# A change to a kernel

A Trainium2 kernel in raw Bass. Each change is traced through the code before it is run; then its result is given, and at the end why.

## The inputs

From the reference program:

~~~python
kernel_name = 'mk_gnn_resnorm_d2_gnn_r32_9b8321'
~~~

The reference program's inputs, by name, type and shape:

~~~text
x: float32 [3125, 128]
src: int32 [103125]
dst: int32 [103125]
edge_type_8: int32 [103125]
edge_weight: float32 [103125]
L0_gnn_conv_w: float32 [3, 128, 128]
L0_gnn_conv_b: float32 [3, 128]
L0_gnn_lin_w: float32 [128, 512]
L0_gnn_lin_b: float32 [128]
L1_gnn_bases: float32 [4, 128, 128]
L1_gnn_w_comp: float32 [8, 4]
~~~

## The kernel

This version passes the check below. Parts that the changes do not touch are left out, as marked.

~~~python
import concourse.bass as bass
from concourse import mybir
from contextlib import ExitStack
def build_program(nc, x, src, dst, etype, eweight, conv_w, conv_b, lin_w, lin_b, bases, w_comp, out):
    fp32, bf16 = mybir.dt.float32, mybir.dt.bfloat16
    i32, u32 = mybir.dt.int32, mybir.dt.uint32
    ALU = mybir.AluOpType
    ACT = mybir.ActivationFunctionType
    AX = mybir.AxisListType
    ds = bass.ds
    P = 128
    N, D = x.shape
    E = src.shape[0]
    LAYERS = conv_w.shape[0]
    RELS, NB = w_comp.shape
    BLK = 125
    NBLK = N // BLK
    ROWL = E // BLK
    TILES = -(-E // P)
    TPB = 33
    BT = 3
    TB = TPB // BT
    GB = [0, 12, 24, TPB]
    DN = 64
    DH = 16
    SN = N - DN * DH
    NCHK = -(-SN // P)
    LNODES = SN - P * (NCHK - 1)
# ... lines 29 to 36 stand in the diff
    assert NCHK == DH + 1 and DN == 8 * QD and PAIRS == P * PG
    PADN = 4095
    assert N == NBLK * BLK and E == ROWL * BLK and 0 < LNODES <= P
    BW = 5
# ... lines 41 to 46 left out
    NSMP = E // SSTEP // BLK
    GRP = 4
    GN = GRP * BW
    NGRP = -(-(N // BW) // GRP)
    CH = 480
    GPC = CH // GN
    NCH = -(-N // CH)
    LASTG = NGRP - GPC * (NCH - 1)
    CW = [CH] * (NCH - 1) + [N - CH * (NCH - 1)]
    SW = [CH] * (NCH - 1) + [LASTG * GN]
    COFF = [CH * NBLK * c for c in range(NCH)]
# ... lines 58 to 60 left out
    WN = 48
    WBACK = 21
    LO = [P * j // TPB - WBACK for j in range(TPB)]
    MAGIC = 12582912.0
# ... lines 65 to 69 left out
    with ctx:
        def sb(name, shape, dt):
            return ctx.enter_context(nc.sbuf_tensor(name, shape, dt))
        def sem(name):
            return ctx.enter_context(nc.semaphore(name))
        ps = ctx.enter_context(nc.psum_tensor("ps", [P, 8, 512], fp32))
        arena = sb("arena", [P, ADJ], bf16)
# ... lines 77 to 96 left out
        def carve(byte, cols, dt, size):
            return arena[:, byte // 2:(byte + cols * size) // 2].bitcast(dt)
        dstP = carve(0, ROWL, i32, 4)
# ... lines 100 to 102 left out
        swin = carve(13056, UB * SSTEP, i32, 4).rearrange("p (b e) -> p b e", b=UB)
        swinf = carve(16384, UB * SSTEP, fp32, 4).rearrange("p (b e) -> p b e", b=UB)
        EW = UB * WIN
        dwin = carve(20480, EW, i32, 4).rearrange("p (b e) -> p b e", b=UB)
        ewin = carve(25600, EW, i32, 4).rearrange("p (b e) -> p b e", b=UB)
# ... lines 108 to 112 left out
        raws = [carve(72000 + 3584 * a, RAW, dt, 4).rearrange("p (b e) -> p b e", b=7)
                for a, dt in enumerate((i32, i32, i32, fp32))]
        rawf = [carve(86400 + 3584 * a, RAW, fp32, 4).rearrange("p (b e) -> p b e", b=7) for a in range(3)] + [raws[3]]
        edgeT = [carve(97280 + 3328 * a, TILES, dt, 4) for a, dt in enumerate((fp32, u32, fp32, fp32))]
# ... lines 117 to 124 left out
        uflat = arena[:, 50304 // 2:(50304 + 7168 + 16384) // 2]
        sT = [uflat[:, 1280 * a:1280 * (a + 1)] for a in range(2)]
        identb = arena[:, 47616 // 2:47616 // 2 + P]
        totals = carve(47872, 4, fp32, 4)
# ... lines 129 to 136 stand in the diff
        hot = [[uflat[:, 3584 + OHC * (2 * s + a):3584 + OHC * (2 * s + a + 1)].rearrange("p (j v t) -> p j v t", v=P, t=2)
                for a in range(2)] for s in range(SLOTS // 2)]
        iota_v = uflat[:, 2560:2560 + 2 * P].rearrange("p (v t) -> p v t", t=2)
        over = uflat[:, 2560 + 2 * P:2560 + 2 * P + 2 * NGRP].bitcast(fp32)
        above = [arena[:, 74000 // 2 + 500 * s:74000 // 2 + 500 * (s + 1)] for s in range(SLOTS)]
        RB = CH * NBLK * 2
        h_old = [carve(RB * l, N, fp32, 4) for l in range(LAYERS)]
        basesS = carve(12544, NB * D, fp32, 4).rearrange("p (b d) -> p b d", b=NB)
        srcI = carve(14592, TS, u32, 4)
# ... lines 146 to 160 stand in the diff
        carry = carve(118592, NB * P, fp32, 4)
        aggf = carve(120640, NB * P, fp32, 4).rearrange("p (b n) -> p b n", b=NB)
        aggD = carve(122688, NB * DN, fp32, 4).rearrange("p (b n) -> p b n", b=NB)
        bnst = carve(123712, UBT * 8, fp32, 4).rearrange("p (t s) -> p t s", t=UBT)
# ... lines 165 to 169 left out
        idxg = carve(124448, TPB, u32, 4)
        iota_w = carve(124608, CODES, fp32, 4)
# ... lines 172 to 177 left out
        x1rD = dinv_all[:, 0:DH * D].rearrange("p (s d) -> p s d", s=DH)
        hotD = dinv_all[:, DH * D:DH * D + 8 * BLK].rearrange("p (s i v) -> p s i v", s=2, i=4)
        MS = 4
        mov = hT[:, 0:MS * BT * NB * WN].rearrange("p (s i b w) -> p s i b w", s=MS, i=BT, b=NB)
        movD = u[:, :, :, :].rearrange("p s k d -> p (s k d)")[:, 0:2 * 8 * NB * CODES].bitcast(fp32).rearrange("p (s i b w) -> p s i b w", s=2, i=4, b=NB)
        H4 = 12544
        g_h = [carve(H4 * l, N, fp32, 4) for l in range(LAYERS)]
        g_hs = carve(H4 * 3, N, fp32, 4)
        g_iota = carve(H4 * 4, N, fp32, 4)
        g_hot = carve(H4 * 5, N, fp32, 4)
        G0 = H4 * 6
        g_dst, g_src, g_w, g_ty = [carve(G0 + 3328 * a, TILES, dt, 4) for a, dt in enumerate((fp32, u32, fp32, fp32))]
# ... lines 190 to 233 left out
        s_tot = sem("totals_ready")
# ... lines 235 to 244 left out
        s_agg = sem("aggregated")
# ... lines 246 to 261 left out
        s_stl = sem("window_starts_loaded")
        s_wpos = sem("window_starts_known")
        s_wraw = sem("node_windows_loaded")
        s_wflt = sem("node_windows_as_floats")
        s_nid = sem("node_numbers_made")
        s_wjob = sem("node_windows_transposed")
        s_wev = sem("node_windows_copied")
        s_rel = sem("coefficients_of_layer_done")
# ... lines 270 to 295 left out
        s_vch = sem("dve_chain")
# ... lines 297 to 332 left out
        GC = UBT * BLK
        GW = [min(N, GC * (c + 1)) - GC * c for c in range(NUB)]
# ... lines 335 to 352 left out
        def general_pool(pool):
# ... lines 354 to 358 left out
            for p in range(1, PASSES):
# ... lines 360 to 364 left out
                with pool.Fori(0, TILES) as t:
# ... lines 366 to 368 left out
                    nc.gpsimd.indirect_dma_start(out=g_rows[:, :], out_offset=None, in_=table,
                                                 in_offset=bass.IndirectOffsetOnAxis(ap=g_idx1[:, 0:1], axis=0)).then_inc(e_ga[p - 1], 16)
        def general_act(act):
            act.wait_ge(e_mm, TILES + 1)
            for c in range(NUB):
                ins = nc.scalar.activation(dinv_all[:, GC * c:GC * c + GW[c]], ps[:, c, 0:GW[c]], ACT.Sqrt, bias=onesf[:, 0:1])
# ... lines 375 to 382 left out
        def general_dve(dve, link):
# ... lines 384 to 394 left out
            def onehots(p):
                with dve.Fori(0, TILES) as t:
# ... lines 397 to 399 left out
                    if p <= LAYERS:
                        V.tensor_scalar(g_hot[:, :], g_iota[:, :], g_dst[:, ds(t, 1)], None, ALU.is_equal).then_inc(e_hot, 1)
                    else:
                        co = g_coef[:, ds(t, 1), p - 1 - LAYERS]
                        V.tensor_scalar(g_hot[:, :], g_iota[:, :], g_dst[:, ds(t, 1)], co, ALU.is_equal, ALU.mult).then_inc(e_hot, 1)
# ... lines 405 to 409 left out
            for l in range(LAYERS):
                link(V.tensor_copy(g_h[l][:, :], hT[:, :]))
                V.tensor_tensor(g_hs[:, :], hT[:, :], dinv_all[:, :], ALU.mult).then_inc(e_hs, 1)
# ... lines 413 to 419 left out
                for c in range(NUB):
                    w, at = GW[c], GC * c
# ... lines 422 to 424 left out
                    V.tensor_scalar(m, z, bias, 0.0, ALU.add, ALU.min).then_inc(e_min, 1)
# ... lines 426 to 428 left out
                    V.scalar_tensor_tensor(h, m, -1.0, h, ALU.add, ALU.add).then_inc(e_h, 1)
                    dve.wait_ge(e_h, NUB * l + c + 1)
            link(V.tensor_tensor(g_xb[0:BLK], g_xb[0:BLK], g_linb[0:BLK, None, :].broadcast_to([BLK, NBLK, D]), ALU.add))
            def take(n, j, into):
# ... lines 433 to 435 left out
                V.tensor_tensor(o, ps[0:BLK, 7, 0:nb * D].rearrange("p (s d) -> p s d", d=D), o, ALU.add).then_inc(e_lc, 1)
            def norm(r, v):
                for s in range(NBLK):
                    link(V.bn_stats(g_bn[0:BLK, 0:6], v[0:BLK, s, :]))
                    ins = V.bn_aggr(g_mv[0:BLK, s, :], g_bn[0:BLK, 0:6])
                    ins.then_inc(e_var, 1) if s == NBLK - 1 else link(ins)
                dve.wait_ge(e_std, r + 1)
                link(V.reciprocal(g_std[0:BLK, 0:NBLK], g_std[0:BLK, 0:NBLK]))
                for s in range(NBLK):
                    ins = V.tensor_scalar(v[0:BLK, s, :], v[0:BLK, s, :], g_mv[0:BLK, s, 0:1], g_std[0:BLK, s:s + 1], ALU.subtract, ALU.mult)
                    ins.then_inc((e_x1, e_y)[r], 1) if s == NBLK - 1 else link(ins)
# ... lines 447 to 453 left out
            for b in range(NB):
                onehots(1 + LAYERS + b)
                for c in range(NUB):
                    ins = V.tensor_copy(g_hs[:, GC * c:GC * c + GW[c]], ps[:, c, 0:GW[c]])
                    ins.then_inc(e_agg, 1)
# ... lines 459 to 462 left out
        def general_pe(pe):
# ... lines 464 to 507 left out
            for b in range(NB):
# ... lines 509 to 513 left out
                for j in range(NUB):
                    pe.wait_ge(e_lc, NUB * (1 + b) + j)
                    for q, s in enumerate(blocks_of(j)):
# ... lines 517 to 519 left out
        def _(sp):
            sp.dma_start(dstP[0:BLK, :], dst.rearrange("(p t) -> p t", t=ROWL)).then_inc(s_dst, 16)
            for a, arr in enumerate((dst, src, etype, eweight)):
                sp.dma_start(raws[a][:, 0:6, :], arr[0:BIG * P].rearrange("(b p e) -> p b e", p=P, e=P)).then_inc(s_raw[a], 16)
            sp.wait_ge(s_pad, 4)
            for a, arr in enumerate((dst, src, etype, eweight)):
                sp.dma_start(raws[a][0:TAILR - 1, 6, :], arr[BIG * P:E - LEFT].rearrange("(p e) -> p e", e=P)).then_inc(s_raw[a], 16)
                sp.dma_start(raws[a][TAILR - 1:TAILR, 6, 0:LEFT], arr[E - LEFT:E].rearrange("(p e) -> p e", e=LEFT)).then_inc(s_raw[a], 16)
            sp.dma_start(wst, conv_w.rearrange("l o i -> o l i")).then_inc(s_wl, 16)
            sp.dma_start(lst, lin_w).then_inc(s_wl, 16)
            with nc.allow_non_contiguous_dma(reason="three short columns"):
                sp.dma_start(convb[:, :], conv_b.rearrange("l d -> d l")).then_inc(s_wl, 16)
            sp.dma_start(compB[:, :], w_comp.rearrange("(o r) b -> o (r b)", o=1).broadcast_to([P, RELS * NB])).then_inc(s_wl, 16)
# ... lines 533 to 538 left out
            for a, t in enumerate((dlT, edgeT[1], edgeT[2], edgeT[3], edgeT[0])):
                sp.dma_start(edge_d[a], t[:, :]).then_inc(s_edst, 16)
            sp.wait_ge(s_dinvd, 16)
            with nc.allow_non_contiguous_dma(reason="a column per row block"):
# ... lines 543 to 553 stand in the diff
            sp.dma_start(h_old[0], hT[:, :]).then_inc(s_hs, 16)
            A0 = NCH * (LAYERS - 1)
            sp.wait_ge(s_edst, 80)
            sp.dma_start(srcI[:, :], edge_d[1][:, 0:TS]).then_inc(s_back[0], 16)
            sp.dma_start(dl[:, :], edge_d[0][:, 0:TS]).then_inc(s_back[0], 16)
            sp.dma_start(basesS[:, :, :], bases.rearrange("b i o -> i b o")).then_inc(s_back[0], 16)
            sp.dma_start(wE[:, 0:DC], edge_d[3][:, 0:DC]).then_inc(s_back[1], 16)
            sp.dma_start(tyE[:, 0:DC], edge_d[2][:, 0:DC]).then_inc(s_back[1], 16)
# ... lines 562 to 568 stand in the diff
            for j in range(NUB):
                b0, b1 = blocks_of(j)[0], blocks_of(j)[-1] + 1
                sp.wait_ge(s_x1, j + 1)
                sp.dma_start(x1_d[b0 * BLK:b1 * BLK, :].rearrange("(s p) d -> p s d", p=BLK), xb[0:BLK, b0:b1, :]).then_inc(s_x1d, 16)
# ... lines 573 to 576 left out
            with sp.If(covered == 1):
                sp.wait_ge(s_x1d, 16 * NUB)
                sp.dma_start(x1r[:, 0:NCHK - 1, :], x1_d[0:FULL, :].rearrange("(s p) d -> p s d", p=P)).then_inc(s_x1r, 16)
                sp.dma_start(x1r[0:LNODES, NCHK - 1, :], x1_d[FULL:SN, :]).then_inc(s_x1r, 16)
                sp.dma_start(x1rD[0:DN], x1_d[SN:N, :].rearrange("(s p) d -> p s d", p=DN)).then_inc(s_x1r, 16)
                sp.wait_ge(s_y, 1)
                sp.dma_start(out[0:P, :], ystage[:, 0, :]).then_inc(s_out, 16)
                out_w = out[SN:N, :].rearrange("(s p) d -> s p d", p=DN)
                with sp.Fori(1, NCHK - 1) as c:
                    sp.wait_ge(s_dy, c)
                    sp.dma_start(out_w[ds(c - 1, 1), :, :].rearrange("s p d -> (s p) d"), ystageD[0:DN, 0, :]).then_inc(s_dout, 16)
                    sp.wait_ge(s_y, c + 1)
                    sp.dma_start(out_v[ds(c, 1), :, :].rearrange("s p d -> (s p) d"), ystage[:, 0, :]).then_inc(s_out, 16)
                sp.wait_ge(s_dy, DH)
                sp.dma_start(out[N - DN:N, :], ystageD[0:DN, 0, :]).then_inc(s_dout, 16)
                sp.wait_ge(s_y, NCHK)
                sp.dma_start(out[FULL:SN, :], ystage[0:LNODES, 0, :]).then_inc(s_out, 16)
                sp.wait_ge(s_out, 16 * NCHK)
                sp.wait_ge(s_dout, 16 * DH)
# ... lines 596 to 598 left out
        def _(pool):
            for a in range(4):
                nc.gpsimd.memset(raws[a][:, 6, :], PADN if a == 0 else 0).then_inc(s_pad, 1)
            nc.gpsimd.iota(thr[:, :], pattern=[[BW, NBUK]], base=0, channel_multiplier=0, allow_small_or_imprecise_dtypes=True).then_inc(s_iota, 1)
            nc.gpsimd.iota(thr_g[:, :], pattern=[[BW * P, UB]], base=0, channel_multiplier=BW, allow_small_or_imprecise_dtypes=True).then_inc(s_iota, 1)
            nc.gpsimd.iota(iota_f[:, :], pattern=[[1, P]], base=0, channel_multiplier=-1, allow_small_or_imprecise_dtypes=True).then_inc(s_iota, 1)
            nc.gpsimd.iota(iota_v[:, :, :], pattern=[[1, P], [0, 2]], base=0, channel_multiplier=0, allow_small_or_imprecise_dtypes=True).then_inc(s_iota, 1)
            nc.gpsimd.iota(baseT[:, :], pattern=[[P, TILES]], base=0, channel_multiplier=0, allow_small_or_imprecise_dtypes=True).then_inc(s_iota, 1)
# ... lines 607 to 614 left out
            for b in range(UB):
                nc.gpsimd.indirect_dma_start(out=swin[:, b, :], out_offset=None, in_=edges_of[0],
                                             in_offset=bass.IndirectOffsetOnAxis(ap=idx_s[:, b:b + 1], axis=0)).then_inc(s_swin, 16)
            pool.wait_ge(s_idxw, 1)
            for b in range(UB):
                for a, win in enumerate((dwin, ewin)):
                    nc.gpsimd.indirect_dma_start(out=win[:, b, 0:WUSE], out_offset=None, in_=edges_of[a],
                                                 in_offset=bass.IndirectOffsetOnAxis(ap=idx_w[:, b:b + 1], axis=0)).then_inc(s_bwin, 16)
            for t in range(NUB + 1):
                if t < NUB:
# ... lines 625 to 627 left out
                    nc.gpsimd.tensor_tensor(wk, wk, u[0:BLK, b0:b0 + nb, 0, :], ALU.subtract).then_inc(s_r1, 1)
                if t >= 1:
                    b0, nb = blocks_of(t - 1)[0], len(blocks_of(t - 1))
                    pool.wait_ge(s_mid, t)
                    wk = work[0:BLK, (t - 1) % 3, 0:nb * D].rearrange("p (s d) -> p s d", d=D)
# ... lines 633 to 648 stand in the diff
            nc.gpsimd.iota(iota_w[:, :], pattern=[[1, CODES]], base=0, channel_multiplier=0, allow_small_or_imprecise_dtypes=True).then_inc(s_zero, 1)
            nc.gpsimd.memset(carry[:, :], 0.0).then_inc(s_zero, 1)
            pool.wait_ge(s_agg, NCH * (LAYERS - 1) + 6)
            nc.gpsimd.iota(iota_l[:, :], pattern=[[1, BLK]], base=0, channel_multiplier=0, allow_small_or_imprecise_dtypes=True).then_inc(s_zero, 1)
# ... lines 653 to 655 left out
            with pool.If(covered == 1):
                def gathers(c, first, count=TPB):
                    for g in range(sum(1 for a in GB if a < count)):
# ... lines 659 to 662 left out
                        nc.gpsimd.tensor_tensor(fst[:, 12:13], epst[:, 0:1], epst[:, 0:1], ALU.add).then_inc(s_pch, 1)
                        for j in range(GB[g], min(count, GB[g + 1])):
                            nc.gpsimd.indirect_dma_start(out=gat[:, j, :], out_offset=None, in_=x1_d,
                                                         in_offset=bass.IndirectOffsetOnAxis(ap=idxg[:, j:j + 1], axis=0)).then_inc(s_g[j // BT], 16)
# ... lines 667 to 673 left out
        def _(act):
            for a in range(3):
                act.wait_ge(s_raw[a], 48)
                nc.scalar.copy(rawf[a][:, 0:6, :], raws[a][:, 0:6, :]).then_inc(s_rawf, 1)
                nc.scalar.copy(rawf[a][0:TAILR, 6, :], raws[a][0:TAILR, 6, :]).then_inc(s_rawf, 1)
            n = 0
            def take(dest, rows, cols):
                nonlocal n
                act.wait_ge(s_job, n + 1)
                nc.scalar.copy(dest, ps[0:rows, n % 7, 0:cols]).then_inc(s_ev, 1)
# ... lines 684 to 694 left out
            for a in range(2):
                for q in range(3):
# ... lines 697 to 699 left out
                    for bb in range(nb):
                        ins = nc.scalar.copy(o[:, bb, :, :], ps[:, n % 7, 256 * bb:256 * bb + 256].rearrange("p (h g) -> p h g", h=2))
                        if bb == nb - 1:
                            ins.then_inc(s_ev, 1)
                        else:
                            ins.then_inc(s_ach, 1)
                    n += 1
            act.wait_ge(s_edst, 80)
            act.wait_ge(s_tot, 2)
            act.wait_ge(s_const, 6)
            act.wait_ge(s_ev, NJ)
            def write_block(c, i, slot):
# ... lines 712 to 714 left out
                at = i * (2 * GN) + slot * GN
                nc.scalar.copy(region[:, :, at:at + GN], ps[:, 3 + k % SLOTS, 0:GN * NBLK].rearrange("p (n s) -> p s n", s=NBLK), saturate=False).then_inc(s_ach, 1)
                counts = ps[:, 3 + k % SLOTS, 0:GN * NBLK]
                nc.scalar.activation(above[k % SLOTS], counts, ACT.Relu, bias=minus7[:, 0:1], accum_out=over[:, k:k + 1]).then_inc(s_adj, 1)
            def parts(l, t):
                if t < NUB:
                    b0, nb = blocks_of(t)[0], len(blocks_of(t))
                    act.wait_ge(s_uf, NUB * l + t + 1)
                    nc.scalar.copy(u[0:BLK, b0:b0 + nb, 0, :], work[0:BLK, t % 3, 0:nb * D].rearrange("p (s d) -> p s d", d=D)).then_inc(s_hi, 1)
                if 0 < t <= NUB:
                    b0, nb = blocks_of(t - 1)[0], len(blocks_of(t - 1))
                    act.wait_ge(s_r1, NUB * l + t)
                    nc.scalar.copy(u[0:BLK, b0:b0 + nb, 1, :], work[0:BLK, (t - 1) % 3, 0:nb * D].rearrange("p (s d) -> p s d", d=D)).then_inc(s_mid, 1)
            def exps(l, c):
                act.wait_ge(s_rd, 2 * NCH * l + 2 * c + 2)
# ... lines 730 to 735 left out
            for c in range(1, NCH):
# ... lines 737 to 740 left out
                for i in range(1, (GPC if c < NCH - 1 else LASTG) // 2):
                    for slot in range(2):
                        write_block(c, i, slot)
            write_block(NCH - 1, LASTG // 2, 0)
            for c in (NCH - 2, NCH - 1):
                exps(0, c)
# ... lines 747 to 753 stand in the diff
                for c in range(NCH):
                    exps(l, c)
            for j in range(NUB + 1):
# ... lines 757 to 760 left out
                if j > 0:
                    b0, nb = blocks_of(j - 1)[0], len(blocks_of(j - 1))
                    act.wait_ge(s_shift, j)
                    for q in range(b0, b0 + nb):
                        ins = nc.scalar.activation(xb[0:BLK, q, :], xb[0:BLK, q, :], ACT.Identity, bias=shift[0:BLK, q:q + 1], scale=rstd[0:BLK, q:q + 1])
                        ins.then_inc(s_x1, 1) if q == b0 + nb - 1 else ins.then_inc(s_ach, 1)
            act.wait_ge(s_flag, 1)
            covered = act.value_load(flag[0:1, 0:1], min_val=0, max_val=1)
            with act.If(covered == 1):
                act.wait_ge(s_zero, 4)
                nc.scalar.copy(ps[:, 4, 0:CODES], iota_w[:, :]).then_inc(s_iw, 1)
                def onehots(c, k):
                    for i in range(4):
                        ins = nc.scalar.activation(hotD[:, k % 2, i, :], iota_l[:, :], ACT.Abs, bias=nloD[:, ds(c * (4 * QD) + (4 * k + i), 1)])
                        if i == 3:
                            ins.then_inc(s_abs, 1)
                        else:
                            ins.then_inc(s_ach, 1)
                    act.wait_ge(s_abs, c * QD + (k + 1))
                    hq = hotD[:, k % 2, :, :].rearrange("p i v -> p (i v)")
                    nc.scalar.activation(hq, hq, ACT.Relu, bias=onesf[:, 0:1], scale=-1.0).then_inc(s_ho, 1)
# ... lines 782 to 790 stand in the diff
                            ins.then_inc(s_ach, 1)
                def root(c):
                    act.wait_ge(s_fv, c + 1)
                    nc.scalar.activation(fst[:, 8:9], fst[:, 7:8], ACT.Sqrt, bias=epst[:, 0:1]).then_inc(s_fs, 1)
                def root_dense(h):
                    act.wait_ge(s_dv, h + 1)
                    nc.scalar.activation(fstD[0:DN, 8:9], fstD[0:DN, 7:8], ACT.Sqrt, bias=epst[0:DN, 0:1]).then_inc(s_dsq, 1)
                def copy_dense(h):
                    act.wait_ge(s_dp, h + 1)
                    nc.scalar.copy(aggD[:, :, :].rearrange("p b n -> p (b n)"), ps[:, 5, 0:NB * DN]).then_inc(s_da, 1)
                def chunk(c, rank, half, following=True):
                    for k in range(QD):
                        if k == 0 and rank >= 2:
                            act.wait_ge(s_dp, c - 1)
                        evict(c, k, half)
                        if k < QD - 2:
                            onehots(c, k + 2)
                        elif following:
# ... lines 809 to 819 left out
                with act.Fori(1, DH // 2 - 1) as i:
# ... lines 821 to 832 left out
        def _(dve):
            chain = [0]
            def link(ins):
                chain[0] = chain[0] + 1
                ins.then_inc(s_vch, 1)
                dve.wait_ge(s_vch, chain[0])
# ... lines 839 to 871 left out
            V.scalar_tensor_tensor(baseT[:, 0:TS], dlT[:, 0:TS], float(WN), inT[:, 0:TS], ALU.is_lt, ALU.mult,
                                   accum_out=totals[:, 1:2]).then_inc(s_dl, 1)
# ... lines 874 to 880 left out
            V.scalar_tensor_tensor(swf[:, :, :], hif[:, :, :], float(-BLK), swf[:, :, :], ALU.mult, ALU.add).then_inc(s_win, 1)
# ... lines 882 to 884 left out
            V.scalar_tensor_tensor(hif[:, :, :], dwf[:, :, :], float(NBLK), hif[:, :, :], ALU.mult, ALU.add).then_inc(s_win, 1)
# ... lines 886 to 889 left out
            V.tensor_reduce(totals[:, 0:1], deg[:, :, :], AX.XY, ALU.add).then_inc(s_tot, 1)
            dve.wait_ge(s_tot, 1)
# ... lines 892 to 894 left out
            for k in range(1, BW):
                ins = V.tensor_tensor(nstart[:, :, k], nstart[:, :, k - 1], degc[:, :, k - 1], ALU.add)
                if k < BW - 1:
                    link(ins)
                else:
                    ins.then_inc(s_st, 1)
# ... lines 901 to 904 left out
            V.tensor_copy(flagf[:, 0:1], totals[:, 0:1]).then_inc(s_tot, 1)
            BANK0 = [0, 1, 2, 7, 0, 1, 2]
            def onehots(k, pair, first, groups=2):
                if not first:
                    dve.wait_ge(s_blk, k - (SLOTS - 2))
                for a in range(2):
                    w = (P, QW)[a]
                    codes = sT[a][:, ds(k * 8, 8 * groups)].rearrange("p (j t) -> p j t", t=2)
                    V.tensor_tensor(hot[pair][a][:, 0:GRP * groups, 0:w, :], iota_v[:, None, 0:w, :].broadcast_to([P, GRP * groups, w, 2]),
                                    codes[:, :, None, :].broadcast_to([P, GRP * groups, w, 2]), ALU.is_equal).then_inc(s_hot, 1)
            def scaled(l, t):
# ... lines 916 to 921 left out
                V.tensor_tensor(wk, ps[0:BLK, bank, 0:nb * D].rearrange("p (s d) -> p s d", d=D),
                                dinv_col[0:BLK, b0:b0 + nb, None].broadcast_to([BLK, nb, D]), ALU.mult).then_inc(s_uf, 1)
            def parts(l):
                for t in range(NUB + 2):
                    if t < NUB:
                        scaled(l, t)
                    if 1 <= t <= NUB:
# ... lines 929 to 932 left out
                        V.tensor_tensor(wk, wk, u[0:BLK, b0:b0 + nb, 0, :], ALU.subtract).then_inc(s_r1, 1)
                    if t >= 2:
# ... lines 935 to 938 left out
                        V.tensor_tensor(u[0:BLK, b0:b0 + nb, 2, :], wk, u[0:BLK, b0:b0 + nb, 1, :], ALU.subtract).then_inc(s_u, 1)
                dve.wait_ge(s_u, NUB * l + NUB)
            def post(l, c):
                w, at = CW[c], CH * c
                z, m = work[:, 0, 0:w], work[:, 1, 0:w]
                h = hT[:, at:at + w]
                b = convb[:, ds(l, 1)]
                dve.wait_ge(s_agg, NCH * l + c + 1)
                V.tensor_tensor(z, ps[:, agg_bank(l, c), 0:w], dinv_all[:, at:at + w], ALU.mult).then_inc(s_rd, 1)
                dve.wait_ge(s_rd, 2 * NCH * l + 2 * c + 1)
                V.tensor_scalar(m, z, b, 0.0, ALU.add, ALU.min).then_inc(s_rd, 1)
                dve.wait_ge(s_rd, 2 * NCH * l + 2 * c + 2)
                link(V.tensor_scalar(z, z, b, 0.0, ALU.add, ALU.max))
                link(V.tensor_tensor(h, h, z, ALU.add))
# ... lines 953 to 986 stand in the diff
                if i == 1:
                    dve.wait_ge(s_dinvl, 16)
                if 1 <= i <= NUB:
                    scaled(0, i - 1)
            dve.wait_ge(s_u, NUB)
            for c in range(1, NCH):
                for pair in range(2):
                    onehots(GPC * c + 2 * pair, pair, False)
                if c == 2:
                    dve.wait_ge(s_hs, 32)
# ... lines 997 to 1005 stand in the diff
                        onehots(i * SLOTS + (GPC * c + 2 * pair), pair, False)
            onehots(NGRP - 1, 0, False, groups=1)
            for c in (NCH - 2, NCH - 1):
                post(0, c)
            parts(1)
            dve.wait_ge(s_adj, NGRP)
            link(V.tensor_reduce(excess[:, :], over[:, :], AX.X, ALU.max))
            dve.wait_ge(s_hs, 48)
# ... lines 1014 to 1037 stand in the diff
            for t in range(NUB + 1):
                if t < NUB:
                    b0, nb = blocks_of(t)[0], len(blocks_of(t))
                    dve.wait_ge(s_lin, t + 1)
                    y = xb[0:BLK, b0:b0 + nb, :]
                    link(V.tensor_tensor(y, ps[0:BLK, 5 + t % 3, 0:nb * D].rearrange("p (s d) -> p s d", d=D), y, ALU.add))
                    for q in range(nb):
                        link(V.bn_stats(bnst[0:BLK, q, 0:6], xb[0:BLK, b0 + q, :]))
                    for q in range(nb):
                        ins = V.bn_aggr(mv[0:BLK, b0 + q, :], bnst[0:BLK, q, 0:6])
                        ins.then_inc(s_var, 1) if q == nb - 1 else link(ins)
                    dve.wait_ge(s_var, t + 1)
                if t > 0:
# ... lines 1051 to 1053 left out
                    V.scalar_tensor_tensor(shift[0:BLK, b0:b0 + nb], mv[0:BLK, b0:b0 + nb, 0], -1.0, rstd[0:BLK, b0:b0 + nb],
                                           ALU.mult, ALU.mult).then_inc(s_shift, 1)
# ... lines 1056 to 1060 left out
            with dve.If(covered == 1):
# ... lines 1062 to 1068 left out
                def moving(c, q, head, n=BT):
# ... lines 1070 to 1073 left out
                    for i in range(n):
                        ins = V.scalar_tensor_tensor(mov[:, q % MS, i, :, :], ps[:, 4:5, 0:WN].broadcast_to([P, NB, WN]),
# ... lines 1076 to 1078 left out
                        if i == n - 1:
                            ins.then_inc(s_m, 1)
                def quad(c, k, head):
                    if not head or k >= 2:
                        dve.wait_ge(s_sb, c * QD + (k - 1))
                    for i in range(4):
                        ins = V.scalar_tensor_tensor(movD[:, k % 2, i, :, :], ps[:, 4:5, 0:CODES].broadcast_to([P, NB, CODES]),
# ... lines 1086 to 1088 left out
                        if i == 3:
                            ins.then_inc(s_md, 1)
# ... lines 1091 to 1102 left out
                def stats_dense(h):
# ... lines 1104 to 1108 left out
                    V.bn_aggr(fstD[0:DN, 6:8], fstD[0:DN, 0:6]).then_inc(s_dv, 1)
                def norm_dense(h, first):
# ... lines 1111 to 1114 left out
                    V.tensor_scalar(ystageD[0:DN, 0, :], ystageD[0:DN, 1, :], fstD[0:DN, 6:7], fstD[0:DN, 9:10], ALU.subtract, ALU.mult).then_inc(s_dy, 1)
                    dve.wait_ge(s_dy, h + 1)
                def norm(c, first):
# ... lines 1118 to 1121 left out
                    V.tensor_scalar(ystage[:, 0, :], ystage[:, 1, :], fst[:, 6:7], fst[:, 9:10], ALU.subtract, ALU.mult).then_inc(s_y, 1)
                    dve.wait_ge(s_y, c + 1)
                def chunk(c, rank, count=TPB, following=TPB):
                    at_stats, at_norm = (7, 9) if count == TPB else (6, 6)
                    for q in range(-(-count // BT)):
# ... lines 1127 to 1138 left out
                        if q == 3 and rank >= 1:
                            dve.wait_ge(s_mu, c * TB + 2)
                            V.tensor_tensor(aggf[:, :, :].rearrange("p b n -> p (b n)"), ps[:, 2, 0:NB * P], acc[:, :], ALU.add).then_inc(s_af, 1)
# ... lines 1142 to 1167 left out
        def _(pe):
# ... lines 1169 to 1204 left out
            pe.wait_ge(s_tot, 2)
# ... lines 1206 to 1234 left out
            def own_loops(l, c):
                lo, end = CH * c, CH * c + CW[c]
                while lo < end:
# ... lines 1238 to 1242 left out
                    lo = hi
# ... lines 1244 to 1251 left out
            for c in range(1, NCH):
                pairs = (GPC if c < NCH - 1 else LASTG) // 2
                per = -(-(NBLK - 1) // pairs)
# ... lines 1255 to 1261 left out
                for q in range(per):
                    rows(0, c - 1, q, first=(q == 0))
                for i in range(1, pairs):
                    for half, k in enumerate((GPC * c + 2 * i, GPC * c + 2 * i + 1)):
                        build(k, k % SLOTS, False, c - 1, i * per + half * (per // 2), 3 * (per // 2))
                if c == NCH - 1:
                    build(NGRP - 1, 0, False)
                own_loops(0, c - 1)
                rows(0, c - 1, NBLK - 1, end=True).then_inc(s_agg, 1)
            pe.wait_ge(s_adj, NGRP)
            pe.wait_ge(s_rd, 2 * (NCH - 1 - 3) + 1)
            for s in range(NBLK - 1):
                rows(0, NCH - 1, s, first=(s == 0))
            own_loops(0, NCH - 1)
            rows(0, NCH - 1, NBLK - 1, end=True).then_inc(s_agg, 1)
            for l in range(1, LAYERS):
                if l > 1:
                    pe.wait_ge(s_rel, l - 1)
                for j in range(NUB):
                    pe.wait_ge(s_h, l * NCH + (cover(j) - NCH))
# ... lines 1282 to 1299 stand in the diff
                    for s in range(NBLK - 1):
                        if c == 0 and s % UBT == 0:
                            pe.wait_ge(s_u, NUB * l + s // UBT + 1)
# ... lines 1303 to 1306 left out
                    rows(l, c, NBLK - 1, end=True).then_inc(s_agg, 1)
            pe.wait_ge(s_flag, 1)
            pe.wait_ge(s_rel, LAYERS - 1)
            pe.wait_ge(s_hs, 16 * LAYERS + 16)
            pe.wait_ge(s_back[0], 48)
            for j in range(NUB):
                pe.wait_ge(s_h, NCH * (LAYERS - 1) + cover(j))
                if j >= 3:
                    pe.wait_ge(s_var, j - 2)
                for q, s in enumerate(blocks_of(j)):
# ... lines 1317 to 1323 left out
            with pe.If(covered == 1):
# ... lines 1325 to 1340 left out
                def quad(c, k, head):
# ... lines 1342 to 1345 left out
                    for i in range(4):
                        at = NB * CODES * (i % 2)
# ... lines 1348 to 1350 left out
                def dense(s, half):
# ... lines 1352 to 1417 left out
~~~

## The check

Each version is built for the chip and then run in the instruction-level simulator with its race detector on. The run must end, and the outputs must be finite and agree with the reference within bounds. A version can fail by a data race, a semaphore race, a deadlock, NaN or inf, wrong values, a read of memory that it has not written, or a refusal by the build. The simulator fills memory that was never written with NaN and refuses most reads of bytes that still belong to an earlier tile.

## Change 1, to the kernel above

~~~diff
--- before.py
+++ after.py
@@ -29,8 +29,8 @@
     LTILES = -(-(LNODES * TPB) // P) + 6
     TS = TPB * (NCHK - 1) + LTILES
     PAIRS = DH * DN // 2
-    EC = 3 * (-(-(TS + PAIRS) // 3))
-    DC = EC - PAIRS
+    DC = TS + TS % 2
+    EC = DC + PAIRS
     QD = 8
     CODES = 2 * NBLK
     PG = PAIRS // P
@@ -129,8 +129,8 @@
         flagf = carve(47904, 4, fp32, 4)
         degc = sb("degc", [P, UB, BW], fp32)
         nstart = sb("nstart", [P, UB, BW], fp32)
-        wposf = sb("wposf", [P, 2 * PG], fp32)
-        wpos = sb("wpos", [P, 2 * PG], u32)
+        wposf = sb("wposf", [P, PG], fp32)
+        wpos = sb("wpos", [P, PG], u32)
         excess = sb("excess", [P, 1], fp32)
         minus7 = sb("minus7", [P, 1], fp32)
         OHC = 2 * P * GRP * 2
@@ -146,15 +146,15 @@
         dl = carve(16800, TS, fp32, 4)
         hiD = carve(19008, PAIRS, fp32, 4)
         nloD = carve(21056, PAIRS, fp32, 4)
-        rawD = [carve(RB + PAIRS * 4 * a, PAIRS, dt, 4).rearrange("p (g e) -> p g e", g=PG) for a, dt in enumerate((i32, i32, i32, fp32))]
-        rawDf = [carve(RB + PAIRS * 4 * a, PAIRS, fp32, 4).rearrange("p (g e) -> p g e", g=PG) for a in range(4)]
+        rawD = [carve(2 * RB + 12544 + PAIRS * 4 * a, PAIRS, dt, 4).rearrange("p (g e) -> p g e", g=PG) for a, dt in enumerate((i32, i32, i32, fp32))]
+        rawDf = [carve(2 * RB + 12544 + PAIRS * 4 * a, PAIRS, fp32, 4).rearrange("p (g e) -> p g e", g=PG) for a in range(4)]
         tyE = carve(RB + 12544, EC, fp32, 4)
         wE = carve(RB + 16800, EC, fp32, 4)
         linbB = carve(RB + 21056, D, fp32, 4)
         nodeD = carve(RB + 21568, PAIRS, fp32, 4)
-        dstD = carve(2 * RB + 12544, PAIRS, fp32, 4)
+        dstD = carve(2 * RB + 12544 + PAIRS * 16, PAIRS, fp32, 4)
+        insD = carve(2 * RB + 12544 + PAIRS * 20, PAIRS, fp32, 4)
         coef = carve(2 * RB + 12544, NB * EC, fp32, 4).rearrange("p (b t) -> p b t", b=NB)
-        relw = ps[:, 5:8, 0:EC // 3]
         sD = [carve(at, DN * NB * NBLK, fp32, 4).rearrange("p (m n) -> p m n", n=DN) for at in (23104, 78144)]
         xb = carve(103744, NBLK * D, fp32, 4).rearrange("p (s d) -> p s d", s=NBLK)
         acc = carve(116544, NB * P, fp32, 4)
@@ -543,11 +543,10 @@
                 sp.dma_start(dinv_col[0:BLK, :], dinv_d[0:N].rearrange("(s p) -> p s", p=BLK)).then_inc(s_dinvl, 16)
             sp.dma_start(dinv_all[:, :], dinv_d[0:N].rearrange("(o n) -> o n", o=1).broadcast_to([P, N])).then_inc(s_dinva, 16)
             sp.wait_ge(s_std_d, 16)
-            starts = start_d[SN:N].rearrange("(g h w p) -> h w p g", g=PG, h=4, w=2)
-            with nc.allow_non_contiguous_dma(reason="a word per node"):
+            starts = start_d[SN:N].rearrange("(g h p w) -> w h p g", g=PG, h=4, w=2)
+            with nc.allow_non_contiguous_dma(reason="a word per pair of nodes"):
                 for h in range(4):
-                    for w in range(2):
-                        sp.dma_start(wposf[32 * h:32 * h + 32, PG * w:PG * w + PG], starts[h, w]).then_inc(s_stl, 16)
+                    sp.dma_start(wposf[32 * h:32 * h + 32, :], starts[0, h]).then_inc(s_stl, 16)
             sp.wait_ge(s_ev, NJ)
             sp.wait_ge(s_tot, 2)
             sp.dma_start(h_d[0], hT[:, :]).then_inc(s_hs, 16)
@@ -562,7 +561,6 @@
             sp.dma_start(linbB[:, :], lin_b.rearrange("(o d) -> o d", o=1).broadcast_to([P, D])).then_inc(s_back[1], 16)
             for l in range(1, LAYERS):
                 sp.wait_ge(s_h, NCH * l)
-                sp.wait_ge(s_wjob, 4)
                 sp.dma_start(h_old[l], hT[:, :]).then_inc(s_hs, 16)
             sp.wait_ge(s_agg, A0 + 4)
             sp.dma_start(xb[0:BLK], x.rearrange("(s p) d -> p s d", p=BLK)).then_inc(s_back[4], 16)
@@ -633,16 +631,16 @@
                     nc.gpsimd.tensor_tensor(u[0:BLK, b0:b0 + nb, 2, :], wk, u[0:BLK, b0:b0 + nb, 1, :], ALU.subtract).then_inc(s_u, 1)
             pool.wait_ge(s_ev, NJ)
             pool.wait_ge(s_tot, 2)
-            nc.gpsimd.iota(nodeD[:, :].rearrange("p (h q) -> p h q", h=DH), pattern=[[DN, DH], [1, DN // 2]],
+            nc.gpsimd.iota(nodeD[:, :].rearrange("p (h q) -> p h q", h=DH), pattern=[[DN, DH], [2, DN // 2]],
                            base=SN, channel_multiplier=0, allow_small_or_imprecise_dtypes=True).then_inc(s_nid, 1)
             pool.wait_ge(s_wpos, 1)
+            pool.wait_ge(s_agg, NCH + 1)
             flat = [a.rearrange("(n o) -> n o", o=1) for a in (dst, src, etype, eweight)]
             for a in range(4):
                 for g in range(PG):
-                    for w in range(2):
-                        nc.gpsimd.indirect_dma_start(out=rawD[a][:, g, DN * w:DN * w + DN], out_offset=None, in_=flat[a],
-                                                     in_offset=bass.IndirectOffsetOnAxis(ap=wpos[:, PG * w + g:PG * w + g + 1], axis=0)).then_inc(s_wraw, 16)
-            pool.wait_ge(s_wraw, 16 * 8 * PG)
+                    nc.gpsimd.indirect_dma_start(out=rawD[a][:, g, :], out_offset=None, in_=flat[a],
+                                                 in_offset=bass.IndirectOffsetOnAxis(ap=wpos[:, g:g + 1], axis=0)).then_inc(s_wraw, 16)
+            pool.wait_ge(s_wraw, 16 * 4 * PG)
             for a in range(3):
                 nc.gpsimd.tensor_copy(rawDf[a][:, :, :], rawD[a][:, :, :]).then_inc(s_wflt, 1)
             pool.wait_ge(s_agg, NCH * (LAYERS - 1) + 5)
@@ -747,7 +745,7 @@
             for l in range(1, LAYERS):
                 for t in range(NUB + 1):
                     parts(l, t)
-                if l == 1:
+                if l == LAYERS - 1:
                     for a, o in enumerate((dstD, nloD, tyE[:, DC:EC], wE[:, DC:EC])):
                         act.wait_ge(s_wjob, a + 1)
                         nc.scalar.copy(o, ps[:, 1 + a, 0:PAIRS]).then_inc(s_wev, 1)
@@ -782,9 +780,9 @@
                 def evict(c, k, half):
                     act.wait_ge(s_sb, c * QD + (k + 1))
                     for w in range(2):
-                        at = 4 * k + 2 * w
-                        o = sD[half][0:BLK].rearrange("p m (t n) -> p m t n", t=2)[:, :, :, at:at + 2]
-                        ins = nc.scalar.copy(o, ps[0:BLK, 6 + w, 0:2 * NB * CODES].rearrange("p (n m t) -> p m t n", n=2, t=2))
+                        at = 8 * k + 4 * w
+                        o = sD[half][0:BLK, :, at:at + 4].rearrange("p m (n t) -> p m n t", t=2)
+                        ins = nc.scalar.copy(o, ps[0:BLK, 6 + w, 0:2 * NB * CODES].rearrange("p (n m t) -> p m n t", n=2, t=2))
                         if w == 1:
                             ins.then_inc(s_se, 1)
                         else:
@@ -953,34 +951,35 @@
                 dve.wait_ge(s_exp, NCH * l + c + 1)
                 V.scalar_tensor_tensor(h, m, -1.0, h, ALU.add, ALU.add).then_inc(s_h, 1)
                 dve.wait_ge(s_h, NCH * l + c + 1)
-            def thirds(v):
-                return v.rearrange("p (k n) -> p k n", k=3)
-            def relation(r):
-                link(V.scalar_tensor_tensor(relw, thirds(tyE[:, :]), float(r), thirds(wE[:, :]), ALU.is_equal, ALU.mult))
+            def relation(r, dense):
+                lo, n, k = (DC, PAIRS, 1) if dense else (0, DC, 2)
+                part = lambda v: v.rearrange("p (k n) -> p k n", k=k)
+                relw = ps[:, 5:5 + k, 0:n // k]
+                link(V.scalar_tensor_tensor(relw, part(tyE[:, lo:lo + n]), float(r), part(wE[:, lo:lo + n]), ALU.is_equal, ALU.mult))
                 for b in range(NB):
                     s = compB[:, r * NB + b:r * NB + b + 1]
-                    cb = thirds(coef[:, b, :])
+                    cb = part(coef[:, b, lo:lo + n])
                     if r == 0:
                         ins = V.tensor_scalar(cb, relw, s, None, ALU.mult)
                     else:
                         ins = V.scalar_tensor_tensor(cb, relw, s, cb, ALU.mult, ALU.add)
-                    if r % (RELS // 2) == RELS // 2 - 1 and b == NB - 1:
+                    if r == RELS - 1 and b == NB - 1:
                         ins.then_inc(s_rel, 1)
-                        dve.wait_ge(s_rel, r // (RELS // 2) + 1)
+                        dve.wait_ge(s_rel, 2 if dense else 1)
                     else:
                         link(ins)
             def windows():
                 dve.wait_ge(s_wev, 4)
                 dve.wait_ge(s_nid, 1)
-                link(V.tensor_scalar(nodeD[DN:P, :], nodeD[DN:P, :], float(DN // 2), None, ALU.add))
-                link(V.scalar_tensor_tensor(dstD[:, :], dstD[:, :], 0.0, nodeD[:, :], ALU.add, ALU.is_equal, accum_out=totals[:, 3:4]))
-                link(V.tensor_tensor(wE[:, DC:EC], wE[:, DC:EC], dstD[:, :], ALU.mult))
+                link(V.tensor_tensor(dstD[:, :], dstD[:, :], nodeD[:, :], ALU.subtract))
+                link(V.tensor_scalar(insD[:, :], dstD[:, :], 0.0, None, ALU.is_ge))
+                link(V.scalar_tensor_tensor(insD[:, :], dstD[:, :], 2.0, insD[:, :], ALU.is_lt, ALU.mult, accum_out=totals[:, 3:4]))
+                link(V.tensor_tensor(wE[:, DC:EC], wE[:, DC:EC], insD[:, :], ALU.mult))
                 link(V.tensor_scalar(hiD[:, :], nloD[:, :], 0.5, 1.0 / BLK, ALU.add, ALU.mult))
                 link(V.tensor_scalar(hiD[:, :], hiD[:, :], -0.5, MAGIC, ALU.add, ALU.add))
                 link(V.tensor_scalar(hiD[:, :], hiD[:, :], MAGIC, None, ALU.subtract))
                 link(V.scalar_tensor_tensor(nloD[:, :], hiD[:, :], float(BLK), nloD[:, :], ALU.mult, ALU.subtract))
-                link(V.tensor_scalar(hiD[0:DN, :], hiD[0:DN, :], 2.0, None, ALU.mult))
-                link(V.tensor_scalar(hiD[DN:P, :], hiD[DN:P, :], 2.0, 1.0, ALU.mult, ALU.add))
+                link(V.scalar_tensor_tensor(hiD[:, :], hiD[:, :], 2.0, dstD[:, :], ALU.mult, ALU.add))
                 link(V.tensor_tensor(totals[:, 1:2], totals[:, 1:2], totals[:, 3:4], ALU.add))
             for i in range(GPC // 2):
                 onehots(2 * i, i % 2, i < 2)
@@ -997,9 +996,9 @@
                     dve.wait_ge(s_dinva, 16)
                 if c >= 2:
                     post(0, c - 2)
-                if c == 3:
-                    dve.wait_ge(s_stl, 128)
-                    link(V.tensor_scalar(wposf[:, :], wposf[:, :], 0.0, float(E - DN), ALU.max, ALU.min))
+                if c == 4:
+                    dve.wait_ge(s_stl, 64)
+                    link(V.tensor_scalar(wposf[:, :], wposf[:, :], 0.0, float(E - P), ALU.max, ALU.min))
                     V.tensor_copy(wpos[:, :], wposf[:, :]).then_inc(s_wpos, 1)
                 with dve.Fori(1, (GPC if c < NCH - 1 else LASTG) // SLOTS) as i:
                     for pair in range(2):
@@ -1014,24 +1013,26 @@
             dve.wait_ge(s_back[1], 48)
             for c in range(NCH):
                 post(1, c)
-                if c == 0:
-                    windows()
-                    V.tensor_scalar(totals[:, 2:3], excess[:, :], 0.0, float(E) / P, ALU.is_equal, ALU.mult).then_inc(s_tot, 1)
-                elif c <= RELS // 2:
-                    relation(c - 1)
+                if 1 <= c <= RELS // 2:
+                    relation(2 * c - 2, False)
+                    relation(2 * c - 1, False)
             L = LAYERS - 1
             parts(L)
             dve.wait_ge(s_hs, 16 * LAYERS + 16)
             for c in range(NCH):
                 post(L, c)
-                if c == 1:
+                if c == 0:
+                    windows()
+                    V.tensor_scalar(totals[:, 2:3], excess[:, :], 0.0, float(E) / P, ALU.is_equal, ALU.mult).then_inc(s_tot, 1)
+                if c == 3:
                     dve.wait_ge(s_totp, 1)
                     link(V.tensor_scalar(flagf[0:1, 0:3], ps[0:1, 7, 0:3], float(E), None, ALU.is_equal))
                     link(V.tensor_tensor(flagf[0:1, 0:1], flagf[0:1, 0:1], flagf[0:1, 1:2], ALU.mult))
                     link(V.tensor_tensor(flagf[0:1, 0:1], flagf[0:1, 0:1], flagf[0:1, 2:3], ALU.mult))
                     V.tensor_copy(flag[0:1, 0:1], flagf[0:1, 0:1]).then_inc(s_flag, 1)
                 if 1 <= c <= RELS // 2:
-                    relation(RELS // 2 + c - 1)
+                    relation(2 * c - 2, True)
+                    relation(2 * c - 1, True)
                 if c == RELS // 2 + 1:
                     dve.wait_ge(s_back[4], 16)
                     link(V.tensor_tensor(xb[0:BLK], xb[0:BLK], linbB[0:BLK, None, :].broadcast_to([BLK, NBLK, D]), ALU.add))
@@ -1282,18 +1283,18 @@
                     if j >= 3:
                         pe.wait_ge(s_uf, NUB * l + j - 2)
                     products(l, j)
-                if l == 1:
+                if l == LAYERS - 1:
                     pe.wait_ge(s_wflt, 3)
                     for a in range(4):
                         for g in range(PG):
                             last = T.transpose(ps[:, 1 + a, P * g:P * (g + 1)], rawDf[a][:, g, :], ident[:, :])
                         last.then_inc(s_wjob, 1)
                 for c in range(NCH):
-                    if l == 1 and c == 1:
+                    if l == LAYERS - 1 and c == 1:
                         pe.wait_ge(s_wev, 4)
                     if c >= 5:
                         pe.wait_ge(s_rd, 2 * NCH * l + 2 * (c - 5) + 1)
-                    if l == LAYERS - 1 and c == 1:
+                    if l == LAYERS - 1 and c == 3:
                         pe.wait_ge(s_tot, 3)
                         pe.wait_ge(s_dl, 1)
                         T.matmul(ps[0:1, 7, 0:3], onesf[:, 0:1], totals[:, 0:3], start=True, stop=True).then_inc(s_totp, 1)
~~~

### Trace

1. Hunks, in order.
- Constants: `DC = TS + TS % 2`, `EC = DC + PAIRS`.
- `wposf`, `wpos` shrink to `[P, PG]`.
- `rawD`, `rawDf` move from byte `RB` to `2 * RB + 12544`; `dstD` moves up by `PAIRS * 16`; `insD` is new at `PAIRS * 20`; `coef` keeps its base; the fixed `relw` goes.
- SP: four `s_stl` loads instead of eight, one start per node pair.
- SP: `s_wjob` wait before `h_old[l]` removed.
- Pool: `nodeD` steps by 2; gathers wait for `s_agg >= NCH + 1`; 4·PG gathers of 128 elements on `s_wraw`.
- ACT: window copies move to layer LAYERS-1; `evict` interleaves nodes.
- DVE: `relation(r, dense)`, new `windows`, `wpos` made at c == 4, the sparse relations in layer 1, windows and dense relations in layer L.
- PE: window transposes move to LAYERS-1, the totals matmul to c == 3.

2. Sizes. `identb` at 47616 follows `nodeD` at RB + 21568 + 2048, so RB = 24000. With CH = 480 this gives NBLK = 25, N = 3125, NCH = 7. `sD[1]` at 78144 plus 64·NB·25·4 ends at `xb`, 103744, for NB = 4. SN = 2101, NCHK = 17, LNODES = 53, LTILES = 20, TS = 548, PAIRS = 512, PG = 4. New DC = 548 and EC = 1060 (old 550 and 1062). `coef` ends at 60544 + 16960 = 77504, below 78144. `tyE` takes 4240 bytes of a 4256-byte gap, so it fits.

3. Does the pair indexing agree? `(g h p w)` gives node SN + 256g + 64h + 2p + w; `starts[0, h]` puts the first node of pair 128g + 32h + p on partition 32h + p, column g. The transpose into `ps[:, 1 + a, P*g:...]` makes column 128g + partition the pair. `nodeD` column 32h + q holds SN + 64h + 2q, the same pair. They agree for pairs 0, 1 and 511 (nodes 2101, 2103, 3123).

4. Masking. `dstD - nodeD` is 0 or 1 for an edge of the pair; `insD` is 1 exactly there, and `wE` is multiplied by it. `hiD` becomes 2·block + t. `evict` writes node 8k + 4w + 2n + t, which is 2·(4k + 2w + n) + t. For k = 0, w = 0 nodes 0..3; for k = 7, w = 1 nodes 60..63. Values outside the pair stay finite and carry weight zero.

5. Semaphore counts. `s_stl`: four DMAs, 64, and `dve.wait_ge(s_stl, 64)`. `s_wraw`: 16 gathers, `16 * 4 * PG` = 256. `s_rel`: 1 after the last sparse relation, 2 after the last dense one; PE's layer 2 asks 1 through `l - 1`, and later `LAYERS - 1` = 2. These match with LAYERS = 3, which the three `g_h` slots below `H4 * 3` indicate.

6. Does the moved work deadlock? PE transposes in layer 2 after its products; ACT copies on `s_wjob`; DVE's `windows` waits on `s_wev`; PE waits `s_wev` before c == 1. DVE raises `s_tot` after post(L, 0), and PE asks for it before c == 3, needing only chunks 0 to 2 issued by then. `s_totp` follows and DVE asks after post(L, 3). No cycle appears in the printed lines.

7. The removed `sp.wait_ge(s_wjob, 4)` protected `rawDf` at RB against the `h_old[1]` store at 24000..36500. The raw windows have left that range, so that wait has nothing to protect.

8. New home of the raw windows. `rawD[a]` lies at 60544 + 2048a: a = 0 60544..62592, a = 1 to 64640, a = 2 to 66688, a = 3 to 68736. `dstD` is 68736..70784, `insD` 70784..72832. `h_old[2]` ends at 60500, clear. The earlier tenant `uflat` spans 50304..73856, which the new `s_agg` wait on Pool, past layer 0, appears to address.

9. Question: who else uses 60544..72832 from layer 1 on? `coef = carve(2 * RB + 12544, ...)` has the same base. Row b starts at 60544 + 4240b; its sparse half `coef[:, b, 0:548]` is 60544..62736 for b = 0, 64784..66976 for b = 1, 69024..71216 for b = 2, 73264..75456 for b = 3. So b = 0 covers all of `rawD[0]` and part of `rawD[1]`, b = 1 covers parts of `rawD[2]` and `rawD[3]`, and b = 2 lies over `dstD` and `insD`.

10. When is each written? DVE in layer 1: `post(1, c)`, then for 1 <= c `relation(2 * c - 2, False)`, first at c = 1. `post(1, 1)` waits for `s_agg >= 9`. With r == 0, `V.tensor_scalar(cb, relw, s, None, ALU.mult)` writes the sparse half of every row. Pool starts its gathers once `s_agg >= 8` and `s_wpos >= 1`, so gathers and relation(0) fall in the same stretch.

11. Is there a line that orders them? Gather completion raises `s_wraw`, on which only Pool waits; Pool then raises `s_wflt` by in-place copies, awaited by PE in layer 2. DVE reaches Pool's work only through `windows()`, which waits on `s_wev` and `s_nid` in layer L, after all the sparse relations. Between post(1, 0) and relation(0) the printed DVE lines wait on `s_agg`, `s_rd`, `s_exp`, `s_h` and its own chain, none of which depends on the gathers. PE's aggregations of layer 1 show no wait for them either. The Trainium skill's DMA page says the ordering available is the completion semaphore, and no wait on it separates these two writers. This is an unordered write/write pair on the same SBUF bytes.

12. Would values survive a lucky order? PE transposes `rawDf[0]` only after layer 1's `s_h`, hence after all sparse relations: the transposed destinations would be coefficients. Conversely, ACT's copy into `dstD` in layer 2 overwrites sparse coefficients of b = 2. Even a serial order gives lost data.

13. Weighing. Indices, counts, masks and PSUM layout hold together; the overlay of `rawD`, `dstD`, `insD` on `coef` does not, since the sparse half of `coef` now becomes live a layer earlier. The first encounter should be in layer 1, where window gathers and Pool's conversions meet DVE's coefficient writes without a semaphore. The race detector should report that before any output can be compared; wrong values are the second consequence.

Verdict before the run: it fails with a data race (chance of passing: 4 in 100).

### Result

The version failed with a data race.

~~~text
RaceCondition: Single-core race (core 0)
WRITE(arena) without proper synchronization with prior op WRITE(arena) that updates node_windows_loaded to 16, but this WRITE only waited on node_windows_loaded >= 0. The prior op is SDMA packets on SWDGE queue 0 (qPoolDynamic) engines 0,1,2,3,4,5,6,7,8,9,10,11,12,13,14,15 (#15 on engine 0).
Prior Instruction I-291 :  PL DMACopy out=[dt.int32@arena_set+15136:[[39250, 128], [1, 128]]] in=[dt.int32@in_dst_dram_set:[[1, 103125], [1, 1]], dt.uint32@wpos_set:[[4, 128], [1, 1]], R[Pool_last_index_289]] queue=qPoolDynamic mode=Copy oob_is_err=True cce_op=AluOpType.bypass single_packet=False ant_dge_precooked=False  update:S[node_windows_loaded]+=16
Current Instruction I-3198 : DVE TensorScalarPtr wait:S[dve_chain]>=83 out=[dt.float32@arena_set+15136:[[39250, 128], [1, 548]]] in=[dt.float32@ps_set+2560:[[4096, 128], [512, 2], [1, 274]], dt.float32@compB_set:[[32, 128], [1, 1]]] op0=AluOpType.mult reverse0=False op1=AluOpType.bypass reverse1=False apply_transpose=False is_tensor_scalar_addr=False is_scalar_tensor_tensor=False is_tensor_tensor_scan=False negate_second_output=False  update:S[dve_chain]++1
~~~

## Trying a fix

Steps 9 to 11 found this. I-291 is the first gather into `rawD[0]`; I-3198 is relation 0 writing 548 columns of `coef` row 0, both from element 15136, byte 60544. The four dense quarters of `coef`, 2048 bytes each, lie idle until `windows()` ends; they can house the windows.

~~~diff
--- before.py
+++ after.py
@@ -147,12 +147,13 @@
         hiD = carve(19008, PAIRS, fp32, 4)
         nloD = carve(21056, PAIRS, fp32, 4)
-        rawD = [carve(2 * RB + 12544 + PAIRS * 4 * a, PAIRS, dt, 4).rearrange("p (g e) -> p g e", g=PG) for a, dt in enumerate((i32, i32, i32, fp32))]
-        rawDf = [carve(2 * RB + 12544 + PAIRS * 4 * a, PAIRS, fp32, 4).rearrange("p (g e) -> p g e", g=PG) for a in range(4)]
+        denseB = [2 * RB + 12544 + 4 * (EC * a + DC) for a in range(4)]
+        rawD = [carve(denseB[a], PAIRS, dt, 4).rearrange("p (g e) -> p g e", g=PG) for a, dt in enumerate((i32, i32, i32, fp32))]
+        rawDf = [carve(denseB[a], PAIRS, fp32, 4).rearrange("p (g e) -> p g e", g=PG) for a in range(4)]
         tyE = carve(RB + 12544, EC, fp32, 4)
         wE = carve(RB + 16800, EC, fp32, 4)
         linbB = carve(RB + 21056, D, fp32, 4)
         nodeD = carve(RB + 21568, PAIRS, fp32, 4)
-        dstD = carve(2 * RB + 12544 + PAIRS * 16, PAIRS, fp32, 4)
-        insD = carve(2 * RB + 12544 + PAIRS * 20, PAIRS, fp32, 4)
+        dstD = carve(denseB[0], PAIRS, fp32, 4)
+        insD = carve(denseB[1], PAIRS, fp32, 4)
         coef = carve(2 * RB + 12544, NB * EC, fp32, 4).rearrange("p (b t) -> p b t", b=NB)
         sD = [carve(at, DN * NB * NBLK, fp32, 4).rearrange("p (m n) -> p m n", n=DN) for at in (23104, 78144)]
~~~

The windows sit at 62736, 66976, 71216 and 75456, clear of every sparse half and of `h_old[2]`. ACT writes `dstD` after `s_wjob` counts its transposes; DVE writes `insD` after `s_wev` reaches 4, and dense relations follow on DVE. The last window also covers `above`, ordered likely through `s_adj` and `s_agg`. The left-out lines and a second fault hidden in the moved layer work remain the risk. Chance of passing: 83 in 100.

The patched version passed the check.

The run confirms that the windows, `dstD` and `insD` can share the dense columns of `coef`; it was not repeated on a chip. The patch cures the fault: each tenant now owns its bytes in turn, no wait is added, and nothing of the change is given up. Placing each window in a dense part of its own takes `NB` at least 4, which no printed assert states. The printed lines order ACT's writes of `above` before the gathers, through `.then_inc(s_adj, 1)`, `pe.wait_ge(s_adj, NGRP)` and Pool's wait on `s_agg`; that nothing else uses those bytes while the windows are live rests on left-out lines.

## Why change 1 failed

The deciding rule comes from the Trainium skill's DMA page: only the full completion increment tells that a DMA's data has landed, and DVE's write of `coef` waits for none of it, directly or through another engine. A chip would be harmed too: the buffers are live together, so either order loses data. In the passing kernel `rawD` lay at RB, guarded by `sp.wait_ge(s_wjob, 4)`, and `windows()` used `dstD` before any relation wrote `coef`.

The trace in hindsight. The verdict before the run was right, and steps 9 and 10 decided it together with step 11's finding that no wait on the gathers precedes relation 0. Step 11's "DVE reaches Pool's work only through `windows()`" is false as worded: `dve.wait_ge(s_u, NUB)` also awaits Pool increments, though ones issued before the gathers. Step 12's "the transposed destinations would be coefficients" holds only if the relations write last; if the gathers land last, the coefficients are lost instead (not run). Its second clash, ACT's `dstD` copy over row b = 2 of `coef`, is gone in the patched version, where `dstD` lies in the dense columns of row 0. Step 13's "the sparse half of `coef` now becomes live a layer earlier" is false: the passing kernel already wrote it from relation 0 in layer 1 at c == 1, and what changed is that the raw windows now lie there and `windows()` comes after the sparse relations. Step 8 leaned on unprinted uses of `uflat`, step 5 inferred LAYERS. The patched version keeps the pair indexing and counts of steps 3 to 5, and it passed.

To carry over. When a buffer is re-carved in a hand-laid arena and its consumers are moved to another layer, compute the byte ranges of every name that overlaps the new place, whatever its base. Names that are live together need separate bytes, since no wait saves them; for the others, check that the last use of one is ordered before the first write of the next, DMA destinations included.
